# A change to a kernel

A Trainium2 kernel in raw Bass for eight cores. Each change is traced through the code before it is run; then its result is given, and at the end why.

## The inputs

From the reference program:

~~~python
kernel_name = 'mk_macaron_d1_jaxref_2048_0d897a'
~~~

The reference program's inputs, by name, type and shape, before any split over the cores:

~~~text
L0_attn_hidden_states: float32 [4, 4096, 2048]
L0_attn_Wc: float32 [2048, 1024]
L0_attn_bc: float32 [1024]
L0_attn_Wq: float32 [1024, 1024]
L0_attn_bq: float32 [1024]
L0_attn_Wk: float32 [1024, 1024]
L0_attn_bk: float32 [1024]
L0_attn_Wv: float32 [1024, 1024]
L0_attn_bv: float32 [1024]
L0_attn_rel_bias: float32 [257]
L0_attn_Wd: float32 [1024, 2048]
L0_attn_bd: float32 [2048]
L0_ffn_gate_weight: float32 [8, 2048]
L0_ffn_gate_w: float32 [8, 1408, 2048]
L0_ffn_up_w: float32 [8, 1408, 2048]
L0_ffn_down_w: float32 [8, 2048, 1408]
L0_ffn_sh_gate_w: float32 [2816, 2048]
L0_ffn_sh_up_w: float32 [2816, 2048]
L0_ffn_sh_down_w: float32 [2048, 2816]
~~~

## The kernel

This version passes the check below. Parts that the changes do not touch are left out, as marked.

~~~python
import contextlib
import numpy as np
import concourse.bass as bass
import concourse.mybir as mybir
from concourse.bass_core_rust import IndirectOffsetOnAxis
from concourse.bass_utils import run_bass_kernel_spmd
F32 = mybir.dt.float32
BF16 = mybir.dt.bfloat16
I32 = mybir.dt.int32
U8 = mybir.dt.uint8
AF = mybir.ActivationFunctionType
ALU = mybir.AluOpType
AX = mybir.AxisListType.X
NCORES = 8
H = 2048
HC = 1024
KT = H // 128
JC = HC // 128
TOK = 2048
# ... lines 20 to 25 left out
UNIT = 128
NUG = 5
NDR = 3
class Job:
    pass
class Plan:
    def __init__(self, levels, order, loaders):
        self.levels = levels
        self.row0, self.slot0, row, slot = [], [], 0, 0
        for u, c in levels:
            self.row0.append(row)
            self.slot0.append(slot)
            row, slot = row + u * c * UNIT, slot + c
        self.nslot, self.rows = slot, row
# ... lines 40 to 60 stand in the diff
        j.nq = (m + 3) // 4
        j.G0, j.c0, j.d0, j.D0, j.half, j.eg, j.oc, j.xc = (self.G, self.c, self.d, self.D, self.half, self.eg,
                                                             self.oc, self.xc)
        self.G += j.ng * j.nf
        self.D += 4 * m
        if kind == "S":
            self.half, self.xc = self.half + 4, self.xc + 8
        else:
            self.eg, self.oc = self.eg + 4 * m, self.oc + 4 * j.nq
        for k in range(j.nf):
            self.ug_load.append(self.count(loader + "u", self.c + k, NUG) + (j, k))
# ... lines 72 to 90 stand in the diff
def consts():
    c = np.zeros((128, CST_N), np.float32)
    p = np.arange(128)
# ... lines 94 to 103 left out
RT_CONST, RT_LOGITS, RT_SHIFTED, RT_PREFIX, RT_ROWS, RT_SLOTS = 1, 5, 6, 7, 8, 9
N_CAST = 8 * 15
def cast_chunk(g, D, sems, i):
    if i >= 3:
        g.wait_ge(sems[i % 3], 16 * (i // 3))
    e, r = i // 15, i % 15
    nm, k = ("UG", r) if r < 11 else ("DD", r - 11)
    cols = 2048 if nm == "UG" else 1408
# ... lines 112 to 124 stand in the diff
        nc, pfx = self.nc, self.pfx
        with contextlib.ExitStack() as st:
            def sb(name, shape, dt, **kw):
# ... lines 128 to 134 stand in the diff
            self.xt = sb("xt", [128, 2 * H], F32)
            self.big1, self.big2 = self.xt[:, 0:1024], self.xt[:, H:H + 1024]
            self.hs = sb("hs", [128, 4 * H], BF16)
            self.silu_t = sb("silu", [128, 2 * 512], F32)
# ... lines 139 to 145 stand in the diff
            self.MS = self.L
            self.s1 = sb("s1", [128, 128], F32)
            self.s2 = sb("s2", [128, 128], F32)
            self.selb = sb("selb", [128, 128], BF16)
            self.tot = self.P
# ... lines 151 to 161 stand in the diff
                block.gpsimd(self.pool)
                block.sync(self.sp)
                block.tensor(self.pe)
                block.scalar(self.act)
                block.vector(self.dve)
# ... lines 167 to 172 stand in the diff
        return self.wd[:, (c % NDR) * 5632:(c % NDR + 1) * 5632]
    def load_ug(self, q, job, j):
        c = job.c0 + j
        if c >= NUG:
            _, _, pj, k = self.plan.ug_load[c - NUG]
            q.wait_ge(self.s["ug"], pj.G0 + pj.ng * (k + 1))
        sem = self.s[self.plan.ug_load[c][0]]
        if job.kind == "S":
            q.dma_start(self.ugslot(c).rearrange("p (a b) -> p a b", a=2),
                        self.D["UG"][8 + j // 11, j % 11].rearrange("p (a b) -> p a b", a=2)).then_inc(sem, 16)
        else:
            self.load_expert_chunk(q, job, "UG", 11, j, 4096, 2, self.ugslot(c), sem)
    def load_d(self, q, job, i):
        c = job.d0 + i
        if c >= NDR:
            _, _, pj, k = self.plan.d_load[c - NDR]
            if pj.kind == "R":
                q.wait_ge(self.s["dn"], pj.D0 + pj.m * (k + 1))
            elif k % 2 == 0:
                q.wait_ge(self.s["hf"], pj.half + k // 2 + 1)
            else:
                q.wait_ge(self.s["dn"], pj.D0 + 8 * (k // 2 + 1))
        sem = self.s[self.plan.d_load[c][0]]
        if job.kind == "S":
            q.dma_start(self.dslot(c).rearrange("p (a b) -> p a b", a=4),
                        self.D["DD"][8 + i % 2, i // 2].rearrange("p (a b) -> p a b", a=4)).then_inc(sem, 16)
        else:
            self.load_expert_chunk(q, job, "DD", 4, i, 5632, 4, self.dslot(c), sem)
    def load_expert_chunk(self, q, job, nm, per, i, cols, split, slot, sem):
        if job.loader == "p":
# ... lines 203 to 206 left out
            src = w.rearrange("e c p f -> (e c p f)")[bass.ds(off, size)]
            q.dma_start(slot.rearrange("p (a b) -> p a b", a=split),
                        src.rearrange("(p a b) -> p a b", p=128, a=split)).then_inc(sem, 16)
            q.free_register(q.get_value_cache().lookup(off * 4).val)
        else:
# ... lines 212 to 215 left out
            src = w.rearrange("e c p f -> (e c p f)").bitcast(U8)[bass.ds(off, size)]
            q.dma_start(slot.bitcast(U8), src.rearrange("(p f) -> p f", p=128)).then_inc(sem, 16)
        q.free_register(off.val)
    def load_head(self, q, job):
        if job.kind == "R":
# ... lines 221 to 249 stand in the diff
            for x in range(4):
                g.wait_ge(s["os%d" % x], 16 * len(range(x, self.plan.oc, 4)))
        if t >= 2:
            g.wait_ge(s["cmb"], t - 1)
        for x in range(2):
# ... lines 255 to 258 left out
            ).then_inc(s["hl%d" % k], 16)
    def pool(self, g):
        with g.register(self.pfx + "goff") as self.roff, g.register(self.pfx + "ge0") as e0, \
                g.register(self.pfx + "ge1") as e1:
            self.rexp = (e0, e1)
# ... lines 264 to 310 stand in the diff
                    ).then_inc(s["xs%d" % (n % 2)], 16)
    def sp_base(self, q, t):
# ... lines 313 to 322 stand in the diff
        s = self.s
        q.wait_ge(s["cmb"], t + 1)
        q.dma_start(self.DST[t * 128:(t + 1) * 128, :],
                    self.xt[:, (t % 2) * H:(t % 2 + 1) * H]).then_inc(s["co%d" % (t % 2)], 16)
    def sp(self, q):
        with q.register(self.pfx + "soff") as roff, q.register(self.pfx + "se0") as e0, \
                q.register(self.pfx + "se1") as e1:
            self.roff, self.rexp = roff, (e0, e1)
            self.sp_main(q)
# ... lines 332 to 370 stand in the diff
                    self.load_d(q, job, i)
# ... lines 372 to 379 stand in the diff
            self.sp_sum(q, t)
# ... lines 381 to 399 stand in the diff
        s = self.s
        t.wait_ge(s["re"], 2)
        t.matmul(self.DB[3][:, 128:256], self.cbf[:, 0:128], self.selb[:], start=True, stop=True)
        t.matmul(self.DB[3][:, 256:384], self.cbf[:, 128:256], self.selb[:],
                 start=True, stop=True).then_inc(s["pm"], 1)
    def pe_ug(self, t, job, j):
        s = self.s
        c = job.c0 + j
        w = self.ugslot(c)
        sem, n, _, _ = self.plan.ug_load[c]
        t.wait_ge(s[sem], n)
# ... lines 411 to 420 stand in the diff
                t.matmul(self.GB[G % 2][:, 0:N], w[:, 2048 + k * 128:2048 + (k + 1) * 128], h[:, k, :],
                         start=(k == 0), stop=(k == KT - 1))
            for k in range(KT):
                i = t.matmul(self.UB[G % 2][:, 0:N], w[:, k * 128:(k + 1) * 128], h[:, k, :],
                             start=(k == 0), stop=(k == KT - 1))
            i.then_inc(s["ug"], 1)
    def pe_down_free(self, t, D):
        s = self.s
        if D >= 4:
            first_r, first_s1 = self.S0.D0 + 32, self.S1.D0
            if D - 4 < first_r:
                t.wait_ge(s["evs"], D - 3)
            elif D - 4 < first_s1:
                t.wait_ge(s["evr"], D - 4 - first_r + 1)
            else:
                t.wait_ge(s["evs"], D - 4 - first_s1 + 32 + 1)
    def pe_down_s(self, t, job):
        s = self.s
        for hc in range(4):
            for quad in range(2):
                for half in range(2):
                    c = job.d0 + 2 * hc + half
                    w = self.dslot(c)
                    sem, n, _, _ = self.plan.d_load[c]
                    t.wait_ge(s[sem], n)
                    for ct in range(4):
                        D = job.D0 + 8 * hc + 4 * quad + ct
                        if half == 0:
                            self.pe_down_free(t, D)
                            if D == 0:
                                t.wait_ge(s["rt"], RT_PREFIX)
                        for f in range(11):
                            fk = half * 11 + f
                            if hc == 0 and quad == 0 and ct == 0:
                                t.wait_ge(s["act"], job.G0 + 2 * (fk + 1) - 1)
                            if hc == 0 and quad == 1 and ct == 0 and fk == 0:
                                t.wait_ge(s["act"], job.G0 + 44)
                            a0 = fk * 1024 + quad * 512 + ct * 128
                            i = t.matmul(self.DB[ct][:], self.actb[:, a0:a0 + 128], w[:, f * 512:(f + 1) * 512],
# ... lines 460 to 465 stand in the diff
        s = self.s
        for hc in range(4):
            c = job.d0 + hc
            w = self.dslot(c)
            sem, n, _, _ = self.plan.d_load[c]
            t.wait_ge(s[sem], n)
            for ct in range(job.m):
                D = job.D0 + job.m * hc + ct
                self.pe_down_free(t, D)
                if hc == 0 and ct == 4:
                    t.wait_ge(s["act"], job.G0 + 22)
                for f in range(11):
                    if hc == 0 and ct == 0:
                        t.wait_ge(s["act"], job.G0 + job.ng * f + 1)
                    a0 = f * 1024 + ct * 128
# ... lines 481 to 500 stand in the diff
                self.pe_down_r(t, job)
    def act_x(self, a, tt):
        a.dma_start(self.xt[:, (tt % 2) * H:(tt % 2 + 1) * H],
                    self.SRC[tt * 128:(tt + 1) * 128, :]).then_inc(self.s["xin%d" % (tt % 2)], 16)
    def act_rstd(self, a, tt):
        s = self.s
        sb = (tt % 2) * 32
        st = self.stats
        a.wait_ge(s["lns"], tt + 1)
        a.activation(st[:, sb + 27:sb + 28], st[:, sb + 25:sb + 26], AF.Ln, bias=self.ceps[:, 0:1],
                     scale=1.0).then_inc(s["lnv"], 1)
# ... lines 512 to 517 stand in the diff
        a.dma_start(self.D["SHST"][tt * 128:(tt + 1) * 128, :],
                    self.hs[:, (tt % 4) * H:(tt % 4 + 1) * H]).then_inc(s["st%d" % (tt % 4)], 16)
        if tt + 2 < 16:
            self.act_x(a, tt + 2)
    def act_silu(self, a, job, j, g):
        s = self.s
        G = job.G0 + j * job.ng + g
        N = min(512, job.T - 512 * g)
        a.wait_ge(s["ug"], G + 1)
        if G >= 2:
            a.wait_ge(s["act"], G - 1)
        a.activation(self.silu_t[:, (G % 2) * 512:(G % 2) * 512 + N], self.GB[G % 2][:, 0:N],
                     AF.Silu).then_inc(s["silu"], 1)
    def act_down_s(self, a, job):
        s = self.s
        for k in range(8):
            n = job.xc + k
            hc, row = k // 2, job.row + 512 * (k % 2)
            a.wait_ge(s["evs"], 4 * (n + 1))
            a.dma_start(self.DST[row:row + 512, hc * 512:(hc + 1) * 512].rearrange("(c p) h -> p c h", p=128),
                        self.xt[:, (n % 2) * H:(n % 2 + 1) * H].rearrange("p (c h) -> p c h", c=4)
                        ).then_inc(s["ys%d" % (n % 2)], 16)
    def act_down_r(self, a, job):
# ... lines 541 to 547 stand in the diff
                m = min(4, job.m - 4 * quad)
                ob = self.hs[:, (o % 4) * H:(o % 4) * H + m * 512]
                if o >= 4:
                    a.wait_ge(s["os%d" % (o % 4)], 16 * (o // 4))
                for ct in range(m):
                    g = job.m * hc + 4 * quad + ct
                    D = job.D0 + g
                    a.wait_ge(s["dn"], D + 1)
                    a.copy(ob[:, ct * 512:(ct + 1) * 512], self.DB[D % 4][:]).then_inc(s["evr"], 1)
                a.wait_ge(s["evr"], job.eg + g + 1)
                row = job.row + 512 * quad
# ... lines 559 to 561 left out
    def act(self, a):
# ... lines 563 to 565 left out
        a.wait_ge(s["rt"], RT_CONST)
        for tt in range(8):
# ... lines 568 to 581 stand in the diff
            if job.kind == "S":
                self.act_down_s(a, job)
            else:
                self.act_down_r(a, job)
    def chained(self, v, inst):
        self.vc += 1
        inst.then_inc(self.s["vch"], 1)
        v.wait_ge(self.s["vch"], self.vc)
    def dve_stats(self, v, tt):
        s = self.s
# ... lines 592 to 598 stand in the diff
            i = v.bn_stats(st[:, sb + 6 * k:sb + 6 * k + 6],
                           self.xt[:, x * H + k * 512:x * H + (k + 1) * 512])
            self.chained(v, i)
        v.bn_aggr(st[:, sb + 24:sb + 26], st[:, sb:sb + 24]).then_inc(s["lns"], 1)
    def dve_norm(self, v, tt):
        s = self.s
        x = tt % 2
# ... lines 606 to 619 stand in the diff
        N = min(512, job.T - 512 * g)
        v.wait_ge(s["silu"], G + 1)
        v.wait_ge(s["ug"], G + 1)
        if j == 0 and g == 0 and job.n > 0:
            v.wait_ge(s["dn"], job.D0)
        a0 = j * 1024 + g * 512
        v.tensor_tensor(self.actb[:, a0:a0 + N], self.UB[G % 2][:, 0:N],
                        self.silu_t[:, (G % 2) * 512:(G % 2) * 512 + N], ALU.mult).then_inc(s["act"], 1)
    def dve_down_s(self, v, job):
# ... lines 629 to 647 stand in the diff
                self.chained(v, i)
            else:
                i.then_inc(s["cmb"], 1)
    def route_1(self, v):
        s = self.s
        L3 = self.L[:].rearrange("p (t e) -> p t e", e=8)
        v.wait_ge(s["rt"], RT_LOGITS)
        self.chained(v, v.reduce_max(self.sm[:, 0:16], L3, axis=AX))
        v.tensor_tensor(L3, L3, self.sm[:, 0:16].unsqueeze(2).to_broadcast([128, 16, 8]),
                        ALU.subtract).then_inc(s["rt"], 1)
    def route_2(self, v):
        s, sm, P = self.s, self.sm, self.P
        P3 = P[:].rearrange("p (t e) -> p t e", e=8)
        P4 = P[:].rearrange("p (t g x) -> p t g x", g=4, x=2)
        v.wait_ge(s["re"], 1)
# ... lines 663 to 667 left out
        mine = gm.unsqueeze(3).to_broadcast([128, 16, 4, 4])
# ... lines 669 to 671 left out
        lo = self.cst[:, C_LO4:C_LO4 + 16].rearrange("p (g x) -> p g x", g=4).unsqueeze(1) \
# ... lines 673 to 679 left out
        self.chained(v, v.reduce_sum(gr, b1, axis=AX))
# ... lines 681 to 683 left out
    def route_3(self, v):
        M3 = self.MS[:].rearrange("p (t e) -> p t e", e=8)
        mine = M3.unsqueeze(3).to_broadcast([128, 16, 8, 8])
        other = M3.unsqueeze(2).to_broadcast([128, 16, 8, 8])
        lo = self.cst[:, C_LO8:C_LO8 + 64].rearrange("p (g x) -> p g x", g=8).unsqueeze(1) \
# ... lines 689 to 696 left out
        self.chained(v, v.reduce_sum(A3, b1, axis=AX))
# ... lines 698 to 705 left out
        v.tensor_tensor(self.selb[:], self.s1[:], self.s2[:], ALU.add).then_inc(s["re"], 1)
    def route_5(self, v):
        s, sm = self.s, self.sm
# ... lines 709 to 712 left out
        v.tensor_copy(self.R_[:], self.DB[3][:, 128:256]).then_inc(s["rt"], 1)
        src = tot
        for d, dst in ((1, A), (2, B), (4, A), (8, B)):
            self.chained(v, v.tensor_copy(dst[:, 0:8 * d], src[:, 0:8 * d]))
            self.chained(v, v.tensor_tensor(dst[:, 8 * d:128], src[:, 8 * d:128], src[:, 0:128 - 8 * d], ALU.add))
            src = dst
# ... lines 719 to 727 left out
    def route_level(self, v, lv):
        sm = self.sm
        size, count = self.plan.levels[lv]
# ... lines 731 to 764 left out
    def route_slots(self, v, lv):
        s = self.s
        size, count = self.plan.levels[lv]
# ... lines 768 to 784 left out
            v.tensor_copy(self.eidi[:, 0:n], self.eidf[:, 0:n]).then_inc(s["rt"], 1)
    def route_rows_start(self, v):
        sm = self.sm
        T, prev = sm[:, 200:208], sm[:, 208:216]
# ... lines 789 to 793 left out
    def route_rows(self, v, lv):
        sm = self.sm
        T, prev, nb, t1 = (sm[:, 200 + 8 * k:208 + 8 * k] for k in range(4))
# ... lines 797 to 799 left out
        rows = 128.0 * self.plan.levels[lv][0]
        here, after = self.lv_cols(lv), self.lv_cols(lv + 1)
# ... lines 802 to 817 left out
        v.tensor_copy(self.posi[:], self.posf[:]).then_inc(self.s["rt"], 1)
# ... lines 819 to 841 left out
    def dve(self, v):
        s = self.s
        self.vc = 0
        v.memset(self.ceps[:], EPS).then_inc(s["rt"], 1)
        self.dve_stats(v, 0)
# ... lines 847 to 870 stand in the diff
    def __init__(self, nc, pfx, SRC, DST, WAP, EYE, BT, D, cast_sems):
        self.nc, self.pfx = nc, pfx
        self.SRC, self.DST, self.WAP, self.EYE, self.BT = SRC, DST, WAP, EYE, BT
        self.D, self.cast_sems = D, cast_sems
    def run(self, sem_stack):
        nc, pfx = self.nc, self.pfx
        outer = contextlib.ExitStack()
        with outer:
            def sb(st, name, shape, dt, **kw):
                return st.enter_context(nc.sbuf_tensor(pfx + name, shape, dt, **kw))
            self.s = {n: sem_stack.enter_context(nc.semaphore(pfx + n)) for n in self.SEMS}
# ... lines 882 to 902 left out
                self.hT = sb(st, "hT", [128, KT * TOK], BF16, side="right")
                self.stats = sb(st, "stats", [128, 16], F32, side="right")
# ... lines 905 to 944 left out
    def pool1(self, g):
# ... lines 946 to 949 left out
        for nm, buf in (("bc", self.bcs), ("bk", self.bks), ("bv", self.bvs)):
            g.dma_start(buf[:], self.WAP[nm].rearrange("(j p) -> p j", p=128),
                        allow_slow_non_contiguous=True).then_inc(s["const"], 16)
        g.dma_start(self.bqs[:], self.WAP["bq"].rearrange("(j p) -> p j", p=128),
                    allow_slow_non_contiguous=True).then_inc(s["bq"], 16)
# ... lines 955 to 961 left out
        for tt in range(16):
# ... lines 963 to 970 left out
        for tt in range(16):
# ... lines 972 to 996 left out
        st = self.stats
        a.wait_ge(s["cvec"], 1)
        for tt in range(16):
# ... lines 1000 to 1028 left out
        st = self.stats
# ... lines 1030 to 1035 left out
        for tt in range(16):
# ... lines 1037 to 1056 left out
        for n, buf in zip("qkv", self.wqkv):
# ... lines 1058 to 1093 left out
        for tt in range(16):
# ... lines 1095 to 1108 left out
    def pe3(self, t):
        s = self.s
        for w in range(NWIN):
            for jc in range(JC):
                V = w * JC + jc
# ... lines 1114 to 1157 left out
        for tt in range(16):
# ... lines 1159 to 1188 left out
    def dve3(self, v):
        s = self.s
        for it in range(64):
            V, hh, sl = it // 2, it % 2, it % 2
            w, jc, hb = V // JC, V % JC, hh * 64
# ... lines 1194 to 1214 left out
        for tt in range(16):
            xs = tt % 2
            v.wait_ge(s["x%d" % xs], 16 * (8 + tt // 2 + 1))
# ... lines 1218 to 1222 left out
def build_program():
    nc = bass.Bass("TRN2", target_bir_lowering=False)
    X = nc.dram_tensor("x", [TOK, H], F32, kind="ExternalInput").ap()
    Y = nc.dram_tensor("y", [TOK, H], F32, kind="ExternalOutput").ap()
    X1 = nc.dram_tensor("x1", [TOK, H], F32, kind="Internal").ap()
    X2 = nc.dram_tensor("x2", [TOK, H], F32, kind="Internal").ap()
    EYE = nc.dram_tensor("eye", [128, 128], F32, kind="ExternalInput").ap()
    D = {"GW": nc.dram_tensor("gwT", [H, 8], F32, kind="ExternalInput").ap(),
         "CST": nc.dram_tensor("cst", [128, CST_N], F32, kind="ExternalInput").ap(),
         "UG": nc.dram_tensor("ug", [10, 11, 128, 4096], F32, kind="ExternalInput").ap(),
# ... lines 1233 to 1241 stand in the diff
        ("Wd", [HC, H]), ("bc", [HC]), ("bq", [HC]), ("bk", [HC]), ("bv", [HC]),
        ("bd", [H]))}
# ... lines 1244 to 1252 stand in the diff
    parts = [w.reshape(n, 11, 128, KT, 128).transpose(0, 1, 4, 3, 2).reshape(n, 11, 128, 2048) for w in (up, gate)]
    return np.ascontiguousarray(np.concatenate(parts, axis=3))
# ... lines 1255 to 1258 left out
def kernel(**inputs):
# ... lines 1260 to 1264 left out
    up = np.concatenate([get("up_w"), get("sh_up_w").reshape(2, F, H)], axis=0)
    gate = np.concatenate([get("gate_w"), get("sh_gate_w").reshape(2, F, H)], axis=0)
    down = np.concatenate([get("down_w"), get("sh_down_w").reshape(H, 2, F).transpose(1, 0, 2)], axis=0)
    com = {
# ... lines 1269 to 1275 stand in the diff
        "Wq": np.ascontiguousarray(np.asarray(inputs["L0_attn_Wq"], dtype=f32)),
        "Wk": np.ascontiguousarray(np.asarray(inputs["L0_attn_Wk"], dtype=f32)),
        "Wv": np.ascontiguousarray(np.asarray(inputs["L0_attn_Wv"], dtype=f32)),
        "Wd": np.ascontiguousarray(np.asarray(inputs["L0_attn_Wd"], dtype=f32)),
# ... lines 1280 to 1296 left out
~~~

## The check

Each version is built for the chip and then run in the instruction-level simulator with its race detector on. The run must end, and the outputs must be finite and agree with the reference within bounds. A version can fail by a data race, a semaphore race, a deadlock, NaN or inf, wrong values, a read of memory that it has not written, or a refusal by the build. The simulator fills memory that was never written with NaN and refuses most reads of bytes that still belong to an earlier tile.

## Change 1, to the kernel above

~~~diff
--- before.py
+++ after.py
@@ -40,21 +40,21 @@
         self.jobs, self.ug_load, self.d_load = [], [], []
         self.G = self.c = self.d = self.D = self.half = self.eg = self.oc = self.xc = 0
         self.counts = {}
-        self.tcount, self.tuser = [1, 1, 2], [None, None, None]
-        self.add("S", 8, 0, None, loaders[0], (0, 1), first=True)
+        self.tile = -8
+        self.add("S", 8, 0, None, loaders[0])
         done = [0] * len(levels)
         for u in order:
             lv = [x[0] for x in levels].index(u)
             i = done[lv]
             done[lv] += 1
-            prev = self.jobs[-1].bufs
-            bufs = (0, 1) if u > 4 else ((2,) if 2 not in prev else ((0,) if 0 not in prev else (1,)))
-            self.add("R", u, self.row0[lv] + i * u * UNIT, self.slot0[lv] + i, loaders[1], bufs)
-        self.add("S", 8, 1024, None, loaders[0], (0, 1))
+            self.add("R", u, self.row0[lv] + i * u * UNIT, self.slot0[lv] + i, loaders[1])
+        self.add("S", 8, 1024, None, loaders[0])
         assert done == [c for _, c in levels]
-    def add(self, kind, m, row, slot, loader, bufs, first=False):
+    def add(self, kind, m, row, slot, loader):
         j = Job()
-        j.n, j.kind, j.m, j.row, j.slot, j.loader, j.bufs = len(self.jobs), kind, m, row, slot, loader, bufs
+        j.n, j.kind, j.m, j.row, j.slot, j.loader = len(self.jobs), kind, m, row, slot, loader
+        j.tile = self.tile
+        self.tile += m
         j.T = m * UNIT
         j.ng = (j.T + 511) // 512
         j.nf, j.nd = (22, 8) if kind == "S" else (11, 4)
@@ -72,19 +72,12 @@
         for k in range(j.nd):
             self.d_load.append(self.count(loader + "d", self.d + k, NDR) + (j, k))
         self.c, self.d = self.c + j.nf, self.d + j.nd
-        j.tr = []
-        for b in bufs:
-            if not first:
-                self.tcount[b] += 1
-            j.tr.append((b, self.tcount[b], self.tuser[b]))
-        for b in bufs:
-            self.tuser[b] = j
         self.jobs.append(j)
     def count(self, name, c, ring):
         sem = "%s%d" % (name, c % ring)
         self.counts[sem] = self.counts.get(sem, 0) + 1
         return sem, 16 * self.counts[sem]
-PLAN1 = Plan([(8, 4), (4, 4), (2, 2), (1, 1)], [4, 8, 2, 4, 8, 1, 4, 8, 2, 4, 8], "pp")
+PLAN1 = Plan([(8, 4), (4, 4), (2, 2), (1, 1)], [4, 8, 2, 8, 4, 8, 1, 4, 8, 2, 4], "pp")
 PLAN2 = Plan([(4, 7), (2, 5), (1, 4)], [4, 1, 2, 4, 2, 4, 1, 4, 2, 4, 1, 2, 4, 2, 1, 4], "ps")
 SROWS = max(PLAN1.rows, PLAN2.rows)
 C_LO4, C_LO8, C_E, C_K128, C_SL, C_THR, CST_N = 0, 16, 80, 88, 105, 113, 376
@@ -112,13 +105,17 @@
     g.dma_start(D[nm + "B"][e, k].rearrange("p (c b) -> (p c) b", b=cols),
                 D[nm][e, k].rearrange("p (c b) -> (p c) b", b=cols)).then_inc(sems[i % 3], 16)
 class Ffn:
-    SEMS = ("const cpool rt xin0 xin1 lns lnv h st0 st1 st2 st3 tr0 tr1 tr2 pu0 pu1 pu2 pu3 pu4 pd0 pd1 pd2 ug silu "
-            "act hf dn evs evr xs0 xs1 ys0 ys1 os0 os1 os2 os3 lg re pm hl0 hl1 hl2 hl3 "
-            "sc0 sc1 sc2 sc3 cmb co0 co1 vch").split()
+    SEMS = ("const cpool rt lns lnv h pu0 pu1 pu2 pu3 pu4 pd0 pd1 pd2 ug silu act hf dn "
+            "evs evr os0 os1 os2 os3 lg re pm ta tae tb tbe rg0 rg1 rg2 rg3 tn ids tbl "
+            "cmb vch").split()
+    SHARED = {"st": (4, 16 * 4), "hl": (4, 16 * 8), "xin": (2, 16 * 16), "co": (2, 16 * 8), "xs": (2, 16 * 8),
+              "ys": (2, 16 * 8)}
     SEMS_SP = "su0 su1 su2 su3 su4 sd0 sd1 sd2".split()
-    def __init__(self, nc, pfx, first, plan, SRC, DST, D, cast_sems):
+    def __init__(self, nc, pfx, first, plan, SRC, DST, D, cast_sems, shared):
         self.nc, self.pfx, self.first, self.plan = nc, pfx, first, plan
         self.SRC, self.DST, self.D, self.cast_sems = SRC, DST, D, cast_sems
+        self.shared = shared
+        self.base = {n: 0 if first else per for n, (_, per) in self.SHARED.items()}
         self.jobs = plan.jobs
         self.S0, self.S1, self.R = plan.jobs[0], plan.jobs[-1], plan.jobs[1:-1]
     def run(self, sem_stack):
@@ -128,7 +125,12 @@
                 return st.enter_context(nc.sbuf_tensor(pfx + name, shape, dt, **kw))
             names = self.SEMS + (["z"] if self.first else self.SEMS_SP)
             self.s = {n: sem_stack.enter_context(nc.semaphore(pfx + n)) for n in names}
-            self.hT = sb("hT", [128, 3 * KT * 512], BF16, is_transpose_dest=True)
+            self.s.update(self.shared)
+            self.hT = sb("hT", [128, 3 * KT * 512], BF16)
+            self.rows = self.hT[:, 2 * KT * 512:3 * KT * 512]
+            self.eyeb = sb("eyeb", [128, 128], BF16)
+            self.tid = sb("tid", [128, 16], I32)
+            self.tab = sb("tab", [128, self.plan.rows // 128], I32)
             self.wug = sb("wug", [128, NUG * 4096], BF16)
             self.wd = sb("wd", [128, NDR * 5632], BF16)
             self.actb = sb("actb", [128, 22 * 1024], BF16)
@@ -139,7 +141,6 @@
             self.gwb = sb("gwb", [128, KT * 8], BF16)
             self.cst = sb("cst", [128, CST_N - 256], F32)
             self.cbf = sb("cbf", [128, 256], BF16)
-            self.stats = sb("stats", [128, 2 * 32], F32)
             self.ceps = sb("ceps", [128, 1], F32)
             self.L = sb("L", [128, 128], F32)
             self.P = sb("P", [128, 128], F32)
@@ -151,11 +152,12 @@
             self.A = sb("A", [128, 128], F32)
             self.Bt = sb("B", [128, 128], F32)
             self.sm = sb("sm", [128, 328], F32)
+            self.stats = self.sm[:, 200:264]
             self.w12 = sb("w12", [128, 32], F32)
-            self.posf = sb("posf", [128, 32], F32)
+            self.posf = self.sm[:, 288:320]
             self.posi = sb("posi", [128, 32], I32)
-            self.eidf = sb("eidf", [128, 32], F32)
-            self.eidi = sb("eidi", [128, 32], I32)
+            self.eidf = self.sm[:, 256:288]
+            self.eidi = sb("eidi", [128, 16], I32)
             bank = [st.enter_context(nc.psum_tensor(pfx + "ps%d" % i, [128, 512], F32)) for i in range(8)]
             self.UB, self.GB, self.DB = bank[0:2], bank[2:4], bank[4:8]
             with nc.Block() as block:
@@ -167,6 +169,17 @@
     def ht(self, buf, n):
         b = buf * KT * 512
         return self.hT[:, b:b + KT * n].rearrange("p (k t) -> p k t", k=KT)
+    def row_slot(self, x):
+        return self.rows[:, (x % 4) * H:(x % 4 + 1) * H]
+    def after_down(self, job, i):
+        if job is self.S1:
+            return []
+        nxt, n, i0 = self.jobs[job.n + 1], 4 * job.m, (16 if job is self.S0 else 0)
+        if i < i0:
+            return []
+        total = 4 * nxt.m
+        lo, hi = (i - i0) * total // (n - i0), (i - i0 + 1) * total // (n - i0)
+        return [(nxt, s // 4, s % 4) for s in range(lo, hi)]
     def ugslot(self, c):
         return self.wug[:, (c % NUG) * 4096:(c % NUG + 1) * 4096]
     def dslot(self, c):
@@ -221,29 +234,39 @@
             q.reg_load(self.rexp[job.n % 2], self.eidi[0:1, job.slot:job.slot + 1])
         for j in range(NUG):
             self.load_ug(q, job, j)
-    def pool_scatter(self, g):
+    def pool_table(self, g):
         s = self.s
         g.wait_ge(s["rt"], RT_ROWS)
+        g.wait_ge(s["tn"], 1)
         if self.first:
-            g.wait_ge(s["z"], 16 * ((SROWS + 511) // 512))
-        for x in range(4):
-            g.wait_ge(s["st%d" % x], 16 * 4)
-        for t in range(2):
-            self.pool_hs_load(g, t)
+            g.wait_ge(s["z"], 16)
         for t in range(16):
-            if t + 2 < 16:
-                self.pool_hs_load(g, t + 2)
-            g.wait_ge(s["hl%d" % (t % 4)], 16 * (t // 4 + 1))
             for x in range(2):
                 g.indirect_dma_start(
-                    self.D["HS"], IndirectOffsetOnAxis(ap=self.posi[:, x * 16 + t: x * 16 + t + 1], axis=0),
-                    self.hs[:, (t % 4) * H:(t % 4 + 1) * H], None).then_inc(s["sc%d" % (t % 4)], 16)
-    def pool_hs_load(self, g, t):
-        s = self.s
-        if t >= 4:
-            g.wait_ge(s["sc%d" % (t % 4)], 32 * (t // 4))
-        g.dma_start(self.hs[:, (t % 4) * H:(t % 4 + 1) * H],
-                    self.D["SHST"][t * 128:(t + 1) * 128, :]).then_inc(s["hl%d" % (t % 4)], 16)
+                    self.D["IDX"], IndirectOffsetOnAxis(ap=self.posi[:, x * 16 + t: x * 16 + t + 1], axis=0),
+                    self.tid[:, t:t + 1], None).then_inc(s["ids"], 16)
+        g.wait_ge(s["ids"], 16 * 32)
+        n = self.plan.rows
+        g.dma_start(self.tab[:], self.D["IDX"][0:n, :].rearrange("(u p) o -> p (u o)", p=128),
+                    allow_slow_non_contiguous=True).then_inc(s["tbl"], 16)
+        g.wait_ge(s["tbl"], 16)
+        g.wait_ge(s["lg"], 4)
+        for x in range(4):
+            g.wait_ge(s["st%d" % x], self.base["st"] + 16 * 4)
+    def pool_rows(self, g, job, lo, hi):
+        s = self.s
+        for i in range(lo, min(hi, job.m)):
+            x = job.tile + i
+            if x >= 4:
+                g.wait_ge(s["tb"], 4 * (x - 3))
+            if job.kind == "R":
+                u = job.row // 128 + i
+                g.indirect_dma_start(
+                    self.row_slot(x), None, self.D["SHST"],
+                    IndirectOffsetOnAxis(ap=self.tab[:, u:u + 1], axis=0)).then_inc(s["rg%d" % (x % 4)], 16)
+            else:
+                r = job.row + i * 128
+                g.dma_start(self.row_slot(x), self.D["SHST"][r:r + 128, :]).then_inc(s["rg%d" % (x % 4)], 16)
     def pool_gather(self, g, t):
         s = self.s
         if t == 0:
@@ -264,47 +287,46 @@
             self.pool_main(g)
     def pool_main(self, g):
         s = self.s
+        g.dma_start(self.eyeb[:], self.D["EYE"]).then_inc(s["cpool"], 16)
         g.dma_start(self.gwb[:].rearrange("p (k e) -> p k e", k=KT),
                     self.D["GW"].rearrange("(k p) e -> p k e", p=128)).then_inc(s["cpool"], 16)
         g.dma_start(self.cbf[:], self.D["CST"][:, 0:256]).then_inc(s["cpool"], 16)
-        mine = [job for job in self.jobs if job.loader == "p"]
-        self.load_head(g, mine[0])
+        g.iota(self.tid[:], [[128, 16]], base=0, channel_multiplier=1).then_inc(s["tn"], 1)
+        routed_here = self.R[0].loader == "p"
+        self.load_head(g, self.S0)
         for i in range(NDR):
-            self.load_d(g, mine[0], i)
-        for n, job in enumerate(mine):
-            nxt = mine[n + 1] if n + 1 < len(mine) else None
+            self.load_d(g, self.S0, i)
+        for job in self.jobs:
+            nxt = self.jobs[job.n + 1] if job is not self.S1 else None
+            mine = job.loader == "p"
             for j in range(NUG, job.nf):
-                self.load_ug(g, job, j)
+                if mine:
+                    self.load_ug(g, job, j)
                 if job is self.S1 and j >= 6:
                     self.pool_gather(g, j - 6)
+                if nxt is not None and job is not self.S0 and j == NUG:
+                    self.pool_rows(g, nxt, 0, 4)
             if job is self.S0:
-                self.pool_scatter(g)
+                self.pool_table(g)
+                self.pool_rows(g, nxt, 0, 4)
                 g.wait_ge(s["rt"], RT_SLOTS)
-            if nxt is not None and nxt is not self.S1:
+            if nxt is not None and nxt.loader == "p" and nxt is not self.S1:
                 self.load_head(g, nxt)
-            for i in range(NDR, job.nd):
-                self.load_d(g, job, i)
+            if mine:
+                for i in range(NDR, job.nd):
+                    self.load_d(g, job, i)
+            if nxt is not None:
+                self.pool_rows(g, nxt, 4, 8)
             if nxt is self.S1:
                 self.load_head(g, nxt)
-            if nxt is not None:
+            if nxt is not None and nxt.loader == "p":
                 for i in range(NDR):
                     self.load_d(g, nxt, i)
-    def sp_transpose_rows(self, q, src, row, n, buf):
-        q.dma_start(self.ht(buf, n), src[row:row + n, :], transpose=True).then_inc(self.s["tr%d" % buf], 16)
-    def sp_transpose(self, q, job):
-        s = self.s
-        src = self.D["HS"] if job.kind == "R" else self.D["SHST"]
-        for g, (buf, _, user) in enumerate(job.tr):
-            if user is None:
-                q.wait_ge(s["lg"], 4)
-            else:
-                q.wait_ge(s["ug"], user.G0 + user.ng * user.nf)
-            self.sp_transpose_rows(q, src, job.row + 512 * g, min(512, job.T - 512 * g), buf)
     def sp_xs(self, q, job, k, src):
         s = self.s
         n = job.xc + k
         if n >= 2:
-            q.wait_ge(s["ys%d" % (n % 2)], 16 * (n // 2))
+            q.wait_ge(s["ys%d" % (n % 2)], self.base["ys"] + 16 * (n // 2))
         hc, row = k // 2, job.row + 512 * (k % 2)
         q.dma_start(self.xt[:, (n % 2) * H:(n % 2 + 1) * H].rearrange("p (c h) -> p c h", c=4),
                     src[row:row + 512, hc * 512:(hc + 1) * 512].rearrange("(c p) h -> p c h", p=128)
@@ -313,10 +335,10 @@
         s = self.s
         x = t % 2
         if t < 2:
-            q.wait_ge(s["ys%d" % x], 16 * 4)
-            q.wait_ge(s["ys%d" % (1 - x)], 16 * 4)
+            q.wait_ge(s["ys%d" % x], self.base["ys"] + 16 * 4)
+            q.wait_ge(s["ys%d" % (1 - x)], self.base["ys"] + 16 * 4)
         else:
-            q.wait_ge(s["co%d" % x], 16 * (t // 2))
+            q.wait_ge(s["co%d" % x], self.base["co"] + 16 * (t // 2))
         src = self.DST if t < 8 else self.SRC
         q.dma_start(self.xt[:, x * H:(x + 1) * H], src[t * 128:(t + 1) * 128, :]).then_inc(s["xin%d" % x], 16)
     def sp_sum(self, q, t):
@@ -332,39 +354,23 @@
     def sp_main(self, q):
         s = self.s
         q.dma_start(self.cst[:], self.D["CST"][:, 256:CST_N]).then_inc(s["const"], 16)
-        for g in range(4):
-            for x in range(4):
-                q.wait_ge(s["st%d" % x], 16 * (g + 1))
-            if g == 3:
-                q.wait_ge(s["lg"], 3)
-            self.sp_transpose_rows(q, self.D["SHST"], 512 * g, 512, min(g, 2))
         if self.first:
-            for r in range(0, SROWS, 512):
-                n = min(512, SROWS - r)
-                q.dma_start(self.D["HS"][r:r + n, :].rearrange("(c p) h -> c p h", p=128),
-                            self.D["Z"].unsqueeze(0).to_broadcast([n // 128, 128, H])).then_inc(s["z"], 16)
+            n = SROWS // 128
+            q.dma_start(self.D["IDX"].rearrange("(u p) o -> u (p o)", p=128),
+                        self.D["Z"][0:n, 0:128].bitcast(I32)).then_inc(s["z"], 16)
         q.wait_ge(s["rt"], RT_SLOTS)
         for k in range(8):
             self.sp_xs(q, self.S0, k, self.SRC)
-        for x in range(4):
-            q.wait_ge(s["sc%d" % x], 16 * 8)
-        self.sp_transpose(q, self.R[0])
         if self.R[0].loader == "s":
             for x in range(3):
                 q.wait_ge(self.cast_sems[x], 16 * N_CAST // 3)
             self.load_head(q, self.R[0])
             for i in range(NDR):
                 self.load_d(q, self.R[0], i)
-        for job in self.R:
-            nxt = self.jobs[job.n + 1]
-            if job.loader == "s":
-                late = job in [user for _, _, user in nxt.tr]
+            for job in self.R:
+                nxt = self.jobs[job.n + 1]
                 for j in range(NUG, job.nf):
                     self.load_ug(q, job, j)
-                    if j == 6 and not late:
-                        self.sp_transpose(q, nxt)
-                if late:
-                    self.sp_transpose(q, nxt)
                 if nxt is not self.S1:
                     self.load_head(q, nxt)
                 for i in range(NDR, job.nd):
@@ -372,8 +378,6 @@
                 if nxt is not self.S1:
                     for i in range(NDR):
                         self.load_d(q, nxt, i)
-            else:
-                self.sp_transpose(q, nxt)
         self.sp_base(q, 0)
         self.sp_base(q, 1)
         for t in range(16):
@@ -381,19 +385,48 @@
             if t + 2 < 16:
                 self.sp_base(q, t + 2)
         for x in range(2):
-            q.wait_ge(s["co%d" % x], 16 * 8)
+            q.wait_ge(s["co%d" % x], self.base["co"] + 16 * 8)
         for k in range(8):
             self.sp_xs(q, self.S1, k, self.DST)
         for x in range(2):
-            q.wait_ge(s["ys%d" % x], 16 * 8)
-    def pe_logits(self, t, q, buf, count):
-        s = self.s
-        t.wait_ge(s["tr%d" % buf], 16 * count)
+            q.wait_ge(s["ys%d" % x], self.base["ys"] + 16 * 8)
+    def pe_norm_tile(self, t, tt):
+        s = self.s
+        t.wait_ge(s["h"], tt + 1)
+        h = self.hs[:, (tt % 4) * H:(tt % 4 + 1) * H]
+        for k4 in range(4):
+            n = 4 * tt + k4
+            if n >= 2:
+                t.wait_ge(s["tae"], n - 1)
+            for k in range(4):
+                i = t.matmul(self.DB[n % 2][:, k * 128:(k + 1) * 128], h[:, (4 * k4 + k) * 128:(4 * k4 + k + 1) * 128],
+                             self.eyeb[:], start=True, stop=True)
+            i.then_inc(s["ta"], 1)
+    def pe_row_tile(self, t, job, i, k4):
+        s = self.s
+        x = job.tile + i
+        n = 4 * x + k4
+        if k4 == 0:
+            t.wait_ge(s["rg%d" % (x % 4)], 16 * (x // 4 + 1))
+            if i == 0:
+                t.wait_ge(s["act"], job.G0)
+        if n >= 4:
+            t.wait_ge(s["tbe"], n - 3)
+        b = (self.GB + self.UB)[n % 4]
+        for k in range(4):
+            o = (4 * k4 + k) * 128
+            m = t.matmul(b[:, k * 128:(k + 1) * 128], self.row_slot(x)[:, o:o + 128], self.eyeb[:],
+                         start=True, stop=True)
+        m.then_inc(s["tb"], 1)
+    def pe_logits(self, t, q, buf):
+        s = self.s
+        t.wait_ge(s["tae"], 16 * (q + 1))
+        if q > 0:
+            t.wait_ge(s["rt"], RT_CONST + q)
         h = self.ht(buf, 512)
         for c in range(4):
-            o = 8 * c
             for k in range(KT):
-                i = t.matmul(self.DB[q][:, o:o + 8], h[:, k, c * 128:(c + 1) * 128],
+                i = t.matmul(self.DB[2][:, 8 * c:8 * c + 8], h[:, k, c * 128:(c + 1) * 128],
                              self.gwb[:, k * 8:(k + 1) * 8], start=(k == 0), stop=(k == KT - 1))
         i.then_inc(s["lg"], 1)
     def pe_prefix(self, t):
@@ -411,10 +444,9 @@
         for g in range(job.ng):
             G = job.G0 + j * job.ng + g
             N = min(512, job.T - 512 * g)
-            buf, count, _ = job.tr[g]
-            h = self.ht(buf, N)
-            if j == 0:
-                t.wait_ge(s["tr%d" % buf], 16 * count)
+            h = self.ht(g, N)
+            if j == 0 and job is not self.S0:
+                t.wait_ge(s["tbe"], 4 * (job.tile + job.m))
             if G >= 2:
                 t.wait_ge(s["act"], G - 1)
             for k in range(KT):
@@ -460,6 +492,8 @@
                                          start=(fk == 0), stop=(fk == 21))
                         if half == 1:
                             i.then_inc(s["dn"], 1)
+                            for step in self.after_down(job, D - job.D0):
+                                self.pe_row_tile(t, *step)
                         elif quad == 1 and ct == 3:
                             i.then_inc(s["hf"], 1)
     def pe_down_r(self, t, job):
@@ -481,20 +515,24 @@
                     i = t.matmul(self.DB[D % 4][:], self.actb[:, a0:a0 + 128], w[:, f * 512:(f + 1) * 512],
                                  start=(f == 0), stop=(f == 10))
                 i.then_inc(s["dn"], 1)
+                for step in self.after_down(job, D - job.D0):
+                    self.pe_row_tile(t, *step)
     def pe(self, t):
         s = self.s
-        t.wait_ge(s["cpool"], 32)
-        self.pe_logits(t, 0, 0, 1)
-        self.pe_logits(t, 1, 1, 1)
+        t.wait_ge(s["cpool"], 48)
+        for tt in range(8):
+            self.pe_norm_tile(t, tt)
+            if tt % 4 == 3:
+                self.pe_logits(t, tt // 4, tt // 4)
         for job in self.jobs:
             for j in range(job.nf):
-                if job is self.S0 and j == 8:
-                    self.pe_logits(t, 2, 2, 1)
-                if job is self.S0 and j == 12:
-                    self.pe_logits(t, 3, 2, 2)
+                if job is self.S0 and j in (6, 11):
+                    self.pe_logits(t, 2 if j == 6 else 3, 2)
                 if job is self.S0 and j == 16:
                     self.pe_prefix(t)
                 self.pe_ug(t, job, j)
+                if job is self.S0 and (j < 4 or 6 <= j < 10):
+                    self.pe_norm_tile(t, 8 + j if j < 4 else 6 + j)
             if job.kind == "S":
                 self.pe_down_s(t, job)
             else:
@@ -512,6 +550,16 @@
         a.wait_ge(s["lnv"], 2 * tt + 1)
         a.activation(st[:, sb + 26:sb + 27], st[:, sb + 27:sb + 28], AF.Exp, bias=0.0,
                      scale=-0.5).then_inc(s["lnv"], 1)
+    def act_evict_tile(self, a, tt):
+        s = self.s
+        h = self.ht(min(tt // 4, 2), 512)
+        for k4 in range(4):
+            n = 4 * tt + k4
+            a.wait_ge(s["ta"], n + 1)
+            if tt == 12 and k4 == 0:
+                a.wait_ge(s["lg"], 3)
+            a.copy(h[:, 4 * k4:4 * k4 + 4, (tt % 4) * 128:(tt % 4 + 1) * 128],
+                   self.DB[n % 2][:].rearrange("p (k t) -> p k t", k=4)).then_inc(s["tae"], 1)
     def act_stage(self, a, tt):
         s = self.s
         a.wait_ge(s["h"], tt + 1)
@@ -541,7 +589,7 @@
         s = self.s
         if job is self.R[0]:
             for x in range(4):
-                a.wait_ge(s["sc%d" % x], 16 * 8)
+                a.wait_ge(s["st%d" % x], self.base["st"] + 16 * 4)
         for hc in range(4):
             for quad in range(job.nq):
                 o = job.oc + hc * job.nq + quad
@@ -568,14 +616,18 @@
             self.act_rstd(a, tt)
             if tt > 0:
                 self.act_stage(a, tt - 1)
+                self.act_evict_tile(a, tt - 1)
         self.act_stage(a, 7)
+        self.act_evict_tile(a, 7)
         for job in self.jobs:
             for j in range(job.nf):
                 for g in range(job.ng):
                     self.act_silu(a, job, j, g)
-                if job is self.S0 and j < 8:
-                    self.act_rstd(a, 8 + j)
-                    self.act_stage(a, 8 + j)
+                if job is self.S0 and (j < 4 or 6 <= j < 10):
+                    tt = 8 + j if j < 4 else 6 + j
+                    self.act_rstd(a, tt)
+                    self.act_stage(a, tt)
+                    self.act_evict_tile(a, tt)
                 if job is self.S0 and j == 12:
                     a.wait_ge(s["rt"], RT_SHIFTED)
                     a.activation(self.P[:], self.L[:], AF.Exp).then_inc(s["re"], 1)
@@ -592,7 +644,7 @@
         x = tt % 2
         sb = x * 32
         st = self.stats
-        v.wait_ge(s["xin%d" % x], 16 * (tt // 2 + 1))
+        v.wait_ge(s["xin%d" % x], self.base["xin"] + 16 * (tt // 2 + 1))
         if tt >= 2:
             v.wait_ge(s["h"], tt - 1)
         for k in range(4):
@@ -606,14 +658,15 @@
         sb = x * 32
         v.wait_ge(s["lnv"], 2 * tt + 2)
         if tt >= 4:
-            v.wait_ge(s["st%d" % (tt % 4)], 16 * (tt // 4))
+            v.wait_ge(s["st%d" % (tt % 4)], self.base["st"] + 16 * (tt // 4))
+            v.wait_ge(s["ta"], 4 * (tt - 3))
         v.tensor_scalar(self.hs[:, (tt % 4) * H:(tt % 4 + 1) * H], self.xt[:, x * H:(x + 1) * H],
                         self.stats[:, sb + 24:sb + 25], self.stats[:, sb + 26:sb + 27],
                         ALU.subtract, ALU.mult).then_inc(s["h"], 1)
     def dve_logits(self, v, q):
         s = self.s
         v.wait_ge(s["lg"], q + 1)
-        v.tensor_copy(self.L[:, 32 * q:32 * q + 32], self.DB[q][:, 0:32]).then_inc(s["rt"], 1)
+        v.tensor_copy(self.L[:, 32 * q:32 * q + 32], self.DB[2][:, 0:32]).then_inc(s["rt"], 1)
     def dve_mul(self, v, job, j, g):
         s = self.s
         G = job.G0 + j * job.ng + g
@@ -629,19 +682,33 @@
         s = self.s
         for k in range(8):
             n = job.xc + k
-            v.wait_ge(s["xs%d" % (n % 2)], 16 * (n // 2 + 1))
+            v.wait_ge(s["xs%d" % (n % 2)], self.base["xs"] + 16 * (n // 2 + 1))
             for ct in range(4):
                 v.wait_ge(s["dn"], job.D0 + 4 * k + ct + 1)
                 r = self.xt[:, (n % 2) * H + ct * 512:(n % 2) * H + (ct + 1) * 512]
                 v.scalar_tensor_tensor(r, self.DB[ct][:], 0.5, r, ALU.mult, ALU.add).then_inc(s["evs"], 1)
+                for step in self.after_down(job, 4 * k + ct):
+                    self.dve_evict_rows(v, *step)
+    def dve_evict_rows(self, v, job, i, k4):
+        s = self.s
+        g = i // 4
+        n = 4 * (job.tile + i) + k4
+        h = self.ht(g, min(512, job.T - 512 * g))
+        v.wait_ge(s["tb"], n + 1)
+        v.tensor_copy(h[:, 4 * k4:4 * k4 + 4, (i % 4) * 128:(i % 4 + 1) * 128],
+                      (self.GB + self.UB)[n % 4][:].rearrange("p (k t) -> p k t", k=4)).then_inc(s["tbe"], 1)
+    def dve_down_r(self, v, job):
+        for i in range(4 * job.m):
+            for step in self.after_down(job, i):
+                self.dve_evict_rows(v, *step)
     def dve_combine(self, v, t):
         s = self.s
         x = t % 2
         y = self.xt[:, x * H:(x + 1) * H]
-        v.wait_ge(s["xin%d" % x], 16 * (8 + t // 2 + 1))
+        v.wait_ge(s["xin%d" % x], self.base["xin"] + 16 * (8 + t // 2 + 1))
         for k in range(2):
             hb = 2 * x + k
-            v.wait_ge(s["hl%d" % hb], 16 * (4 + t // 2 + 1))
+            v.wait_ge(s["hl%d" % hb], self.base["hl"] + 16 * (t // 2 + 1))
             i = v.scalar_tensor_tensor(y, self.hs[:, hb * H:(hb + 1) * H], self.w12[:, 16 * k + t:16 * k + t + 1],
                                        y, ALU.mult, ALU.add)
             if k == 0:
@@ -847,24 +914,27 @@
         for tt in range(1, 8):
             self.dve_stats(v, tt)
             self.dve_norm(v, tt - 1)
+            if tt == 6:
+                self.dve_logits(v, 0)
         self.dve_norm(v, 7)
-        self.dve_logits(v, 0)
         self.dve_logits(v, 1)
         for job in self.jobs:
             for j in range(job.nf):
-                if job is self.S0 and j in (8, 12):
-                    self.dve_logits(v, 2 if j == 8 else 3)
+                if job is self.S0 and j in (6, 11):
+                    self.dve_logits(v, 2 if j == 6 else 3)
                 for g in range(job.ng):
                     self.dve_mul(v, job, j, g)
                     if job is self.S0:
                         self.dve_route(v, j, g)
-                if job is self.S0 and j < 8:
-                    self.dve_stats(v, 8 + j)
-                    self.dve_norm(v, 8 + j)
+                if job is self.S0 and (j < 4 or 6 <= j < 10):
+                    self.dve_stats(v, 8 + j if j < 4 else 6 + j)
+                    self.dve_norm(v, 8 + j if j < 4 else 6 + j)
                 if job is self.S1 and 4 <= j < 20:
                     self.dve_combine(v, j - 4)
             if job.kind == "S":
                 self.dve_down_s(v, job)
+            else:
+                self.dve_down_r(v, job)
 class Attn:
     SEMS = ("const cvec bq wc wq wk wv wd x0 x1 lnq lns lnv vch h lt lc mm ev qmm qev vt vpc sm mx ex dg "
             "pt ptc cm cx om oe o0 o1").split()
@@ -1233,9 +1303,10 @@
          "DD": nc.dram_tensor("dd", [10, 4, 128, 5632], F32, kind="ExternalInput").ap(),
          "UGB": nc.dram_tensor("ug_c", [10, 11, 128, 4096], BF16, kind="Internal").ap(),
          "DDB": nc.dram_tensor("dd_c", [10, 4, 128, 5632], BF16, kind="Internal").ap(),
-         "Z": nc.dram_tensor("zeros", [128, H // 2], F32, kind="ExternalInput").ap().bitcast(BF16),
+         "EYE": EYE,
+         "Z": nc.dram_tensor("zeros", [128, 128], F32, kind="ExternalInput").ap(),
          "SHST": nc.dram_tensor("shstage", [TOK, H], BF16, kind="Internal").ap(),
-         "HS": nc.dram_tensor("hslots", [SROWS, H], BF16, kind="Internal").ap(),
+         "IDX": nc.dram_tensor("rowtoken", [SROWS, 1], I32, kind="Internal").ap(),
          "O": nc.dram_tensor("oslots", [SROWS, H], BF16, kind="Internal").ap()}
     WAP = {k: nc.dram_tensor(k, shp, F32, kind="ExternalInput").ap() for k, shp in (
         ("Wc", [H, HC]), ("Wq", [HC, HC]), ("Wk", [HC, HC]), ("Wv", [HC, HC]),
@@ -1244,9 +1315,11 @@
     BT = nc.dram_tensor("bt", [4, 128, WIN], F32, kind="ExternalInput").ap()
     with contextlib.ExitStack() as st:
         cast_sems = [st.enter_context(nc.semaphore("cast%d" % i)) for i in range(3)]
-        Ffn(nc, "f1", True, PLAN1, X, X1, D, cast_sems).run(st)
+        shared = {"%s%d" % (n, i): st.enter_context(nc.semaphore("f%s%d" % (n, i)))
+                  for n, (k, _) in Ffn.SHARED.items() for i in range(k)}
+        Ffn(nc, "f1", True, PLAN1, X, X1, D, cast_sems, shared).run(st)
         Attn(nc, "at", X1, X2, WAP, EYE, BT, D, cast_sems).run(st)
-        Ffn(nc, "f2", False, PLAN2, X2, Y, D, cast_sems).run(st)
+        Ffn(nc, "f2", False, PLAN2, X2, Y, D, cast_sems, shared).run(st)
     return nc
 def pack_ug(up, gate):
     n = up.shape[0]
@@ -1269,7 +1342,7 @@
         "eye": np.eye(128, dtype=f32),
         "gwT": np.ascontiguousarray(get("gate_weight").T),
         "cst": consts(),
-        "zeros": np.zeros((128, H // 2), f32),
+        "zeros": np.zeros((128, 128), f32),
         "ug": pack_ug(up, gate),
         "dd": pack_down(down),
         "Wc": np.ascontiguousarray(np.asarray(inputs["L0_attn_Wc"], dtype=f32)),
~~~

### Trace

1. The diff in order:
- Plan: `bufs`/`tr` leave; `tile` starts at -8 and grows by m; PLAN1 order is permuted.
- Ffn: semaphores `tr*`, `sc*` leave; `ta tae tb tbe rg0-3 tn ids tbl` arrive; st, hl, xin, co, xs, ys become shared, with `base`.
- SBUF: `rows` is the third part of hT; `eyeb`, `tid`, `tab` are new; `stats`, `posf`, `eidf` become columns of `sm`; `eidi` is 16 wide.
- Pool: `pool_table`, `pool_rows` replace the scatter. SP: DMA transposes go, IDX is zeroed.
- PE: `pe_norm_tile` on DB[0:2], `pe_row_tile` on GB/UB, logits on DB[2]. ACT: `act_evict_tile`. DVE: `dve_evict_rows`, `dve_down_r`.
- build_program: IDX [SROWS,1], Z [128,128], EYE, shared semaphores.

2. Plan. The order has four 8s, four 4s, two 2s, one 1, so the assert holds. S0 has tile -8, R[0] tile 0. Rows: (32+16+4+1)*128 = 6784 for PLAN1, 42*128 for PLAN2; slots 11 and 16, which fit `eidi`.

3. Space per partition: removed 256 (stats) + 128 + 128 + 64 = 576 B; added 256 (eyeb) + 64 (tid) + 212 (tab) = 532 B. Even with tab rounded up, there is no growth. Semaphores: 42 + 49 + 16 + 3 + 35 = 145.

4. Do the shared totals equal `base`? FFN1 posts st 4 times each, hl 32/4 = 8, xin 8 from `act_x` plus 8 from `sp_base`, co 8, xs 16/2 = 8, ys 8. These match 64, 128, 256, 128, 128, 128. In FFN2 the mid wait for S0 is base+64 on ys, correct. Each total is awaited in FFN1 (SP on co and ys, DVE on xin, xs, hl, pool on st). The counts agree.

5. Norm transposes. Tile tt writes hs slot tt%4; `dve_norm` waits `ta >= 4*(tt-3)`, for tt=4 the value 4, which is tile 0 read by PE, plus st for the store. PE at n writes DB[n%2] after `tae >= n-1`, i.e. n-2 evicted. Output k*128 with lhsT columns (4k4+k)*128 gives feature block 4k4+k, and the eviction puts it at `h[:, 4*k4:4*k4+4, ...]`. Operands are bf16, PSUM is fp32, and each matmul is its own start/stop group, so clearing the bank's bits harms no open sum, consistent with what the Trainium skill's PSUM page says of first_mm.

6. Startup cycle? DVE at tt=6 waits lg 1. PE needs tae 16, i.e. ACT's evict(3) in its iteration 4, needing lns 5, h 4 and ta; DVE has already done stats(6) and norm(5). norm(5) needs ta 8, tile 1. Logits(1) needs rt 2, posted by logits(0), and tae 32 from ACT's evict(7). No cycle.

7. During S0: tiles 8-11 at j=0..3, 12-15 at j=6..9. PE logits 2 at j=6 needs tae 48 and rt 3; ACT's tile 12 waits lg 3 before overwriting ht(2). DVE logits 2 at j=6 gives rt 4, which logits 3 at j=11 needs with tae 64. DB[2] is therefore read before rewritten. The prefix uses DB[3]; D=0 waits RT_PREFIX, and DB[0:2] are free since logits 3 waited tae 64.

8. Do the `sm` aliases clash? stats (200:264) is last read by `dve_norm` 15, after `lnv` 32 covers ACT. Routing needs RT_LOGITS = 5, posted at j=11, later. eidf at 256:288 and posf at 288:320 are clear of the printed T, prev, nb, t1 (200:232). The column use of `lv_cols` and `route_level` is in lines left out.

9. Table. tid[p,t] = 128t+p by iota, awaited through tn. SP zeroes all 53x128 entries of IDX; pool waits z 16. The 32 scatters have distinct row targets and are all awaited by `ids >= 512` before the table load, which is awaited by tbl 16: the full-semaphore order the Trainium skill's DMA page demands. tab[p,u] = IDX[128u+p], and `u = job.row // 128 + i` fits. FFN2 keeps FFN1's entries in unfilled rows: tokens 0..2047, in bounds and finite, and those outputs are not gathered. The other rows are overwritten.

10. Row slots alias ht(2). Pool waits lg 4, so PE's last read of ht(2) is done, and that followed ACT's writes through tae 64; it also waits st for SHST. Slot reuse waits `tb >= 4*(x-3)`, tile x-4 fully transposed. rg per slot has one DMA in flight, since PE waited for the prior one before that tb.

11. GB/UB reuse: at i=0,k4=0 PE waits `act >= job.G0`, so every silu and multiply of the prior job is done. Later blocks wait `tbe >= n-3`. The next `pe_ug` at j=0 waits `tbe >= 4*(tile+m)`. DVE writes ht(0), ht(1) after tb, posted by PE after the previous job's up/gate matmuls in program order. Both directions are closed.

12. after_down: S0 to R[0] (m=4) gives one block at each i=16..31; 2 to 8 gives 4 per output; 1 to 4 gives 4; 4 to S1 gives 2. PE and DVE enumerate the same sequence. Could DVE be behind what PE awaits? In S0 the eviction of n-4 needs only tb, dn outputs already issued and xs; in R only tb. ACT frees DB by evr independently. No cycle.

13. Pool ordering, job m=2 to 8: rows 0-3 at j=5 need tiles x-4, already transposed. Rows 4-7 follow `load_d(job,3)`, needing dn D0+2, and tb of tiles 0-3. PE reaches tile 4 at output 4, by which those tb values stand. For S1, rows 4-7 precede load_head. In FFN2 pool performs rows only for R jobs and SP the weights; neither blocks the other.

14. Removed waits. The sc wait before `act_down_r` protected hs; st base+64 now does, and PE's reads ended before ACT's last evict. In FFN1, SP no longer passes through R transposes before `sp_base`, but ys base+64 on both halves protects xt and DST rows. `sp_xs` for S0 still waits RT_SLOTS, after the big1/big2 use of xt.

15. Forecast: no fault found. The riskiest new access is the DVE write of hT from GB/UB banks, closed by `t.wait_ge(s["tbe"], 4 * (job.tile + job.m))`, `n - 3` and the act wait. The residual doubt is the unseen `sm` columns. A pass is expected.

Verdict before the run: it passes the check (chance of passing: 83 in 100).

### Result

The version passed the check. It also gave the right result on a Trainium2 chip.

## Why change 1 passed

A near version failed with a data race:

~~~text
RaceCondition: Single-core race (core 0)
READ(f1tid) without proper synchronization with prior op WRITE(f1tid) which is Pool instruction #8, but this READ is only synchronized with Pool instructions through #4. The current op is SDMA packets on SWDGE queue 0 (qPoolDynamic) engines 0,1,2,3,4,5,6,7,8,9,10,11,12,13,14,15 (#28 on engine 0).
Prior Instruction I-49 :  PL Iota out=[dt.int32@f1tid_set:[[16, 128], [1, 16]]] pattern=[[128, 16]] base=0 channel_multiplier=1 
[cut]
~~~

From that version to this one:

~~~diff
--- before.py
+++ after.py
@@ -107,5 +107,5 @@
 class Ffn:
     SEMS = ("const cpool rt lns lnv h pu0 pu1 pu2 pu3 pu4 pd0 pd1 pd2 ug silu act hf dn "
-            "evs evr os0 os1 os2 os3 lg re pm ta tae tb tbe rg0 rg1 rg2 rg3 ids tbl "
+            "evs evr os0 os1 os2 os3 lg re pm ta tae tb tbe rg0 rg1 rg2 rg3 tn ids tbl "
             "cmb vch").split()
     SHARED = {"st": (4, 16 * 4), "hl": (4, 16 * 8), "xin": (2, 16 * 16), "co": (2, 16 * 8), "xs": (2, 16 * 8),
@@ -238,4 +238,5 @@
         s = self.s
         g.wait_ge(s["rt"], RT_ROWS)
+        g.wait_ge(s["tn"], 1)
         if self.first:
             g.wait_ge(s["z"], 16)
@@ -291,5 +292,5 @@
                     self.D["GW"].rearrange("(k p) e -> p k e", p=128)).then_inc(s["cpool"], 16)
         g.dma_start(self.cbf[:], self.D["CST"][:, 0:256]).then_inc(s["cpool"], 16)
-        g.iota(self.tid[:], [[128, 16]], base=0, channel_multiplier=1)
+        g.iota(self.tid[:], [[128, 16]], base=0, channel_multiplier=1).then_inc(s["tn"], 1)
         routed_here = self.R[0].loader == "p"
         self.load_head(g, self.S0)
~~~

The easiest place to break is the token table `tid`. `g.iota(self.tid[:], [[128, 16]], base=0, channel_multiplier=1)` writes it on Pool, and 32 indirect DMAs in `pool_table` read `self.tid[:, t:t + 1]` as their source. Both are issued from the Pool queue, but for the race detector the queue order does not order the DMA's read after the Q7 cores' writes. The wait on `rt` follows DVE's routing, which never reads `tid`. The waits on `z`, `lg` and `st` say nothing of it either.

The deciding pair is `.then_inc(s["tn"], 1)` on the iota and `g.wait_ge(s["tn"], 1)` before the first scatter. The near version lacks exactly these. Its message names the pair: prior op WRITE(f1tid), Pool instruction #8, the Iota I-49, against a READ by SDMA packets on SWDGE queue 0, synchronized only through Pool instructions #4.

The rule comes from the message and the code. The GPSIMD page of the Trainium skill agrees that completion gates what waits on the instruction's semaphore, not what follows on the queue. On a chip, the long routing phase in between would likely have let the iota land first; not run.

The trace in hindsight. The forecast was right. Step 9 decided it: the iota is "awaited through tn", the 32 scatters are awaited at 16 * 32 = 512, and the table load by `tbl` at 16. Recounted and confirmed are 6784 rows, 576 bytes removed against 532 added, 145 semaphores, and 1, 4, 4 and 2 blocks per output. Step 8 left the `lv_cols` and `route_level` columns of `sm` open; step 9's distinct row targets rest on routing lines left out. The pass supports both for the tested inputs only.

To carry over. When a Pool compute instruction fills a buffer that a later DMA from the same Pool queue reads, look for an increment on the producer and a wait on it before the first such DMA, even when long waits for other engines stand between them.
